# A change to a kernel

A Trainium2 kernel in raw Bass. Each change is traced through the code before it is run; then its result is given, and at the end why.

## The inputs

From the reference program:

~~~python
kernel_name = 'mk_gnn_preln_d2_gnn_r64_08cb88'
~~~

The reference program's inputs, by name, type and shape:

~~~text
x: float32 [10000, 512]
src: int32 [2500]
dst: int32 [2500]
edge_attr_20: float32 [2500, 20]
edge_attr_3: float32 [2500, 3]
edge_weight: float32 [2500]
L0_gnn_W_in2f_s: float32 [128, 128]
L0_gnn_W_in2f_v: float32 [128, 128]
L0_gnn_Wf1: float32 [20, 128]
L0_gnn_bf1: float32 [128]
L0_gnn_Wf2: float32 [128, 768]
L0_gnn_bf2: float32 [768]
L0_gnn_W1_s: float32 [256, 128]
L0_gnn_W1_v: float32 [256, 128]
L0_gnn_W2_s: float32 [128, 128]
L0_gnn_W2_v: float32 [128, 128]
L1_gnn_Wq: float32 [512, 512]
L1_gnn_bq: float32 [512]
L1_gnn_Wkv: float32 [1024, 512]
L1_gnn_bkv: float32 [1024]
L1_gnn_Wo: float32 [512, 512]
L1_gnn_bo: float32 [512]
~~~

## The kernel

This version passes the check below. Parts that the changes do not touch are left out, as marked.

~~~python
import math
import numpy as np
import concourse.bass as bass
from concourse import mybir
from contextlib import ExitStack
P = 128
N = 10000
E = 2500
D = 512
C = 128
H = 8
DH = D // H
NRBF = 20
NT = 20
EP = NT * P
G = P - 1
ROWS = EP + 1
KW = G * NT + 1
NHI = N // P + 1
Q = 4
NONE = N
NOROW = 30000
OFF = 20000
PEEL = 4
PEEL_A = 6
CH = 1024
FLAT = N * D // P
EPS = 1e-5
Y0 = 1.0 / math.sqrt(4.0 * math.pi)
Y1 = math.sqrt(3.0 / (4.0 * math.pi))
BIG = 3.0e38
H_SCALE = 2.0 ** 11
W_TOP = 2.0 ** 14
EXPONENT = 0x7F800000
ONE_OVER = 254 << 23
def wait(eng, sem, n):
    if isinstance(n, int) and n <= 0:
        return
    eng.wait_ge(sem, n)
def dma_count(t, b):
    return 8 * (t - b) + 16
def apart(eng, made, *values):
    for v in values:
        if not isinstance(v, int):
            eng.lower_val(v)
    eng.wait_ge(made, 8)
def real(t):
    return not isinstance(t, int) or 0 <= t < NT
def chunk_width(c):
    return FLAT - c * CH if isinstance(c, int) and c == 2 * NT - 1 else CH
def over_tiles(eng, lag, step, peel=PEEL):
    for tau in range(peel):
        step(tau, tau % 2)
    with eng.Fori(0, (NT - peel) // 2) as k:
        step(2 * k + peel, 0)
        step(2 * k + peel + 1, 1)
    for tau in range(NT, NT + lag):
        step(tau, tau % 2)
def gnn_kernel(nc, x, src_cols, edge_cols, f_t, rcut_cols, r_cols,
               w_s, w_v, wf1, bf1, wf2, bf2, w1s, w1v_t, w2s, w2v,
               wq, bq, wk, bk, wv, bv, wo, bo2, out,
               psort, skey, drec, table, x1c):
    f32 = mybir.dt.float32
    i32 = mybir.dt.int32
    bf16 = mybir.dt.bfloat16
    f16 = mybir.dt.float16
    MID = EP // 2
    ALU = mybir.AluOpType
    ACT = mybir.ActivationFunctionType
    AX = mybir.AxisListType
    RC, RF = 1.0 / math.sqrt(C), 1.0 / math.sqrt(2 * C)
    SC_A = Y0 * RC * RF
    SC_B = Y1 / math.sqrt(3.0) * RC * RF
    SC_C = Y1 * RC * RF * RC
    SC_D = Y0 * RC * RF * RC
    SC_S2 = RC
    SCALE = 1.0 / math.sqrt(DH)
    x_flat = x.rearrange("n d -> (n d)").rearrange("(p f) -> p f", p=P)
    out_flat = out.rearrange("n d -> (n d)").rearrange("(p f) -> p f", p=P)
    ctx = ExitStack()
    with ctx:
        def sb(name, shape, dt=f32):
            return ctx.enter_context(nc.sbuf_tensor(name, shape, dt))
        def pb(name, shape, dt=f32):
            return ctx.enter_context(nc.psum_tensor(name, shape, dt))
        def sem(name):
            return ctx.enter_context(nc.semaphore(name))
        def pair(name, shape, dt=f32):
            return [sb(f"{name}{b}", shape, dt) for b in range(2)]
        def sems(name):
            return [sem(f"{name}{b}") for b in range(2)]
        WT = sb("WT", [P, 4, EP])
        XO = sb("XO", [P, NT, D])
# ... lines 94 to 98 left out
        WA = sb("WA", [P, 4, 4, D])
        wq_sb, wk_sb, wv_sb, wo_sb = (WA[:, k] for k in range(4))
        early = WA[:, 3].rearrange("p k d -> p (k d)")
        w_s_sb, w_v_sb, w1v_t_sb, w1vt_b_sb, w2v_sb, wva, wvb = (early[:, k * C:(k + 1) * C] for k in range(7))
# ... lines 103 to 128 left out
        ident, upto, before = sb("ident", [P, P]), sb("upto", [P, P]), sb("before", [P, P])
# ... lines 130 to 143 left out
        M = pair("M", [P, 6, C])
        Pt = pair("Pt", [P, D])
        Dr = pair("Dr", [P, 3 * C])
        xg = pair("xg", [P, D])
        base = pair("base", [P, CH + 2 * H])
        qk, hs_o = sb("qk", [P, 2, D]), sb("hs_o", [P, 4, D])
        sz, se, sp = ([Dr[b][:, k * C:(k + 1) * C] for b in range(2)] for k in range(3))
# ... lines 151 to 199 left out
        spare = XO[:, 5:10, :].rearrange("p a d -> p (a d)")[:, 80:].bitcast(bf16)
        by_src = Sort("src", key_col_i[:, :], rank_s,
                      spare[:, EP:EP + NT * NHI].rearrange("p (t c) -> p t c", t=NT),
                      spare[:, 0:EP].rearrange("p (t c) -> p t c", t=NT),
                      free[0:NHI, 0:EP], key_row[0:NHI, :], M[0],
                      0, [hT[b][:, 0:Q * P // 2].bitcast(bf16) for b in range(2)], h)
        by_dst = Sort("dst", edge_i[:, :, 0], rank_d,
                      free[:, 2 * EP:2 * EP + NT * NHI // 2].bitcast(bf16).rearrange("p (t c) -> p t c", t=NT),
                      vw_f[:, :].bitcast(bf16).rearrange("p (t c) -> p t c", t=NT),
# ... lines 209 to 213 left out
        d_cols = sem("d_cols")
        d_wf, d_wl0, d_wl1 = sem("d_wf"), sem("d_wl0"), sem("d_wl1")
        d_init, d_bias = sem("d_init"), sem("d_bias")
        g_const = sem("g_const")
        v_const = sem("v_const")
        v_keys = sem("v_keys")
        v_unit, s_unit = sem("v_unit"), sem("s_unit")
        p_wv = sem("p_wv")
        p_pre, v_hid, s_soft, p_filt, s_filt, v_filt = (
            sem(n) for n in ("p_pre", "v_hid", "s_soft", "p_filt", "s_filt", "v_filt"))
        base_in, base_out, v_base, g_base = sems("base_in"), sems("base_out"), sem("v_base"), sem("g_base")
        a_x = sems("a_x")
        av_mom, as_std, av_nb, as_h, av_hd, ap_T, as_hT, ap_X, av_M, ap_O, as_D, as_S, av_P = (
# ... lines 227 to 232 left out
        b_x, b_P = sems("b_x"), sems("b_P")
        bv_mask, bv_carry, bp_cum, bp_st, bv_neg, bv_pos, bs_exp, bs_ln, bv_sp, bp_s2, bv_x1, bv_xo = (
            sem(n) for n in ("bv_mask", "bv_carry", "bp_cum", "bp_st", "bv_neg", "bv_pos", "bs_exp", "bs_ln",
                             "bv_sp", "bp_s2", "bv_x1", "bv_xo"))
        v_sorted = sem("v_sorted")
        b_x1c = sems("b_x1c")
# ... lines 239 to 243 left out
        (cv_stats, cv_mom, cs_std, cv_nb, cs_hd, cs_hs, cp_Td, cs_hTd, cv_hTd, cp_Ts, cs_hTs, cv_hTs,
         cp_q, cp_k, cp_v, cv_q, cv_k, cv_a, cp_aT, cs_aT, cv_fwd, cv_e, cp_E, cs_ex, cv_mask,
         cv_v, cv_carry, cv_vw, cp_cum, cv_den, cv_o, cp_oT, cs_oT, cp_y, cv_y, cg_y) = (
            sem("c_" + n) for n in (
                "stats mom std nb hd hs Td hTd_hi hTd_lo Ts hTs_hi hTs_lo q k v qs ks a aTp aTs fwd e E ex mask "
                "vs carry vw cum den o oTp oTs yp yv yg").split())
        def add_bias(eng, c, b, added):
            width = chunk_width(c)
            if not isinstance(c, int):
                apart(eng, g_const, dma_count(c, b))
            wait(eng, base_in[b], dma_count(c, b))
            k, w = max(width // D, 1), min(width, D)
            v = base[b][:, 0:width].rearrange("p (k d) -> p k d", k=k)
            eng.tensor_tensor(v, v, bo_rot[:, 0:w].unsqueeze(1).broadcast_to([P, k, w]), ALU.add)\
               .then_inc(added, 1)
        def high_rows(eng, s):
            for r in range(-(-NT // 8)):
                eng.wait_ge(s.p_turn, r + 1)
                w = min(8, NT - 8 * r) * P
                out, turned = s.hi_rows[:, 8 * P * r:8 * P * r + w], s.rows_bank[:, :].bitcast(bf16)[0:NHI, 0:w]
                if s is by_src:
                    eng.activation(out, turned, ACT.Copy).then_inc(s.s_turn, 1)
                else:
                    eng.tensor_copy(out, turned).then_inc(s.s_turn, 1)
        block = ctx.enter_context(nc.Block())
        @block.sync
        def _(sp_):
# ... lines 271 to 275 left out
            eng.dma_start(bf1_sb[:, :], bf1).then_inc(d_wf, 16)
            eng.dma_start(wf2_sb[:, :, :], wf2).then_inc(d_wf, 16)
            eng.dma_start(bf2_sb[:, :], bf2).then_inc(d_wf, 16)
            eng.dma_start(rcut[:, :], rcut_cols).then_inc(d_wl0, 16)
            eng.dma_start(r_sb[:, :, :], r_cols).then_inc(d_wl0, 16)
            for dst, src in ((w_s_sb, w_s), (w_v_sb, w_v), (w1v_t_sb, w1v_t[0]), (w1vt_b_sb, w1v_t[1]),
                             (w2s_sb, w2s), (w2v_sb, w2v)):
                eng.dma_start(dst[:, :], src).then_inc(d_wl0, 16)
            eng.dma_start(w1s_sb[:, :, :], w1s).then_inc(d_wl0, 16)
            eng.dma_start(bo_rot[:, :], bass.AP(bo2.tensor, 0, [[0, P // 8], [D // 8, 8], [1, D]]))\
               .then_inc(d_bias, 16)
            eng.wait_ge(g_const, 8)
            eng.dma_start(psort[0:1, :], zero_row[:, :]).then_inc(d_init, 16)
            eng.dma_start(skey[0:1, :], none_i[:, 0:1]).then_inc(d_init, 16)
            eng.dma_start(drec[0:1, :], none_i[:, :]).then_inc(d_init, 16)
            eng.dma_start(table.rearrange("(p f) one -> p (f one)", p=P), norow_i).then_inc(d_init, 16)
            for dst, src in ((bq_sb, bq), (bk_sb, bk), (bv_sb, bv), (bo_sb, bo2[:, 0:D])):
                eng.dma_start(dst[:, :], src.partition_broadcast(P)).then_inc(d_bias, 16)
            def sorted_columns(rows, w, s):
                with nc.allow_non_contiguous_dma(reason="columns of keys"):
                    for k, dst in enumerate((ko_i, kn_i)):
                        eng.dma_start(dst[:, :, 0:w], bass.AP(rows.tensor, w * k, [[w, P], [w * G, NT], [1, w]]))\
                           .then_inc(s, 16)
            def base_load(c, b):
                w = chunk_width(c)
                wait(eng, base_out[b], dma_count(c - 2, b))
                eng.dma_start(base[b][:, 0:w], x_flat[:, bass.ds(c * CH, w)]).then_inc(base_in[b], 16)
            def base_store(c, b, added, n):
                w = chunk_width(c)
                wait(eng, added, n)
                eng.dma_start(out_flat[:, bass.ds(c * CH, w)], base[b][:, 0:w]).then_inc(base_out[b], 16)
            def step_a(tau, b):
                if real(tau):
                    base_load(tau, b)
                if real(tau - 1):
                    base_store(tau - 1, 1 - b, v_base, tau)
                if isinstance(tau, int) and tau == 2:
                    eng.wait_ge(by_src.v_rank, NT // Q + 1)
                    eng.wait_ge(by_dst.v_rank, NT // Q + 1)
                    for dst, src in ((wq_sb, wq), (wk_sb, wk), (wv_sb, wv)):
                        eng.dma_start(dst, src).then_inc(d_wl1, 16)
                if isinstance(tau, int) and tau == PEEL_A + 5:
                    eng.wait_ge(g_skey, 16 * NT)
                    eng.wait_ge(v_hid, EP // D + 2)
                    eng.wait_ge(p_filt, 4 * EP // D)
                    sorted_columns(skey, 1, d_sk)
                    eng.dma_start(src_keys, bass.AP(skey.tensor, 0, [[0, P], [1, KW + 1]])).then_inc(d_sk, 16)
            over_tiles(eng, 2, step_a, PEEL_A + 6)
            for b in range(2):
                eng.wait_ge(a_scat[b], 8 * NT)
            def step_b(tau, b):
                if real(tau):
                    wait(eng, bp_st, tau - 1)
                    eng.dma_start(Pt[b][:, :], psort[bass.ds(G * tau, P), :]).then_inc(b_P[b], 16)
                if isinstance(tau, int) and tau == 1:
                    eng.wait_ge(v_sorted, 1)
                    for q in range(2):
                        eng.wait_ge(a_drec[q], 8 * NT)
                    sorted_columns(drec, 2, d_dk)
                    eng.dma_start(records,
                                  bass.AP(drec.tensor, 0, [[0, P], [1, 2 * (KW + 1)]])).then_inc(d_dk, 16)
                    eng.wait_ge(d_wl1, 48)
                    eng.dma_start(wo_sb, wo).then_inc(d_wl1, 16)
                if real(tau - 2):
                    base_load(tau - 2 + NT, b)
                    if not isinstance(tau, int) or tau > 2:
                        base_store(tau - 3 + NT, 1 - b, g_base, tau - 2)
                    wait(eng, bv_x1, tau - 1)
                    eng.dma_start(x1c[bass.ds(P * (tau - 2), P), :], XO[:, tau - 2, :]).then_inc(b_x1c[b], 16)
            over_tiles(eng, 2, step_b)
            base_store(2 * NT - 1, 1, g_base, NT)
            for b in range(2):
                eng.wait_ge(base_out[b], 16 * NT)
                eng.wait_ge(b_x1c[b], 8 * NT)
                eng.wait_ge(c_out[b], 8 * NT)
        @block.gpsimd
        def _(eng):
            eng.iota(dist[:, :], [[1, P]], base=0, channel_multiplier=-1,
                     allow_small_or_imprecise_dtypes=True).then_inc(g_const, 1)
            eng.memset(zero_row[:, :], 0.0).then_inc(g_const, 1)
            eng.memset(none_i[:, :], NONE).then_inc(g_const, 1)
            eng.memset(eps[:, :], EPS).then_inc(g_const, 1)
            eng.memset(half[:, :], 0.5).then_inc(g_const, 1)
            eng.memset(norow_i, NOROW).then_inc(g_const, 1)
            eng.iota(slot_i[:, :], [[P, NT]], base=0, channel_multiplier=1).then_inc(g_const, 1)
            eng.iota(lane[:, :], [[1, P]], base=0, channel_multiplier=0,
                     allow_small_or_imprecise_dtypes=True).then_inc(g_const, 1)
            def wait_apart(eng, s, n):
                if not isinstance(n, int):
                    apart(eng, g_const, n)
                wait(eng, s, n)
            def gather(dst, src, idx, rows, s):
                eng.indirect_dma_start(out=dst, out_offset=None, in_=src,
                                       in_offset=bass.IndirectOffsetOnAxis(ap=idx, axis=0),
                                       bounds_check=rows - 1, oob_is_err=False).then_inc(s, 16)
            def scatter(dst, idx, src, rows, s):
                eng.indirect_dma_start(out=dst, out_offset=bass.IndirectOffsetOnAxis(ap=idx, axis=0),
                                       in_=src, in_offset=None,
                                       bounds_check=rows - 1, oob_is_err=False).then_inc(s, 16)
            def pick(name, t, b, column, users):
                s = g_idx[name]
                for u_ in users:
                    wait_apart(eng, u_[b], dma_count(t - 2, b))
                eng.tensor_copy(idx[name][b][:, :], column[:, t] if len(column.shape) == 3
                                else column[:, bass.ds(t, 1)]).then_inc(s, 1)
                wait_apart(eng, s, t + 1)
                return idx[name][b][:, :]
            eng.wait_ge(v_keys, 1)
            for tau in range(2):
                gather(xg[tau][:, :], x, pick("xa", tau, tau, xidx, []), N, a_x[tau])
            eng.wait_ge(d_init, 64)
            for s in sorts:
                eng.wait_ge(s.v_rank, NT // Q + 1)
            def spread(tau, steps):
                if not isinstance(tau, int) or not 0 <= tau < steps:
                    return ()
                return range(NT * tau // steps, NT * (tau + 1) // steps)
            def step_a(tau, b):
                if real(tau) and not (isinstance(tau, int) and tau < 2):
                    wait_apart(eng, as_h, tau - 1)
                    gather(xg[b][:, :], x, pick("xa", tau, b, xidx, [a_x]), N, a_x[b])
                if real(tau - 5):
                    t = tau - 5
                    wait_apart(eng, av_P, t + 1)
                    wait_apart(eng, as_S, t + 1)
                    scatter(psort, pick("pa", t, 1 - b, rank_s, [a_scat]), Pt[1 - b][:, :], ROWS, a_scat[1 - b])
                if real(tau - 2):
                    scatter(drec, pick("ra", tau - 2, b, rank_d, [a_drec]),
                            pick("ea", tau - 2, b, edge_i, [a_drec]), ROWS, a_drec[b])
                for t in spread(tau - 2, PEEL_A + 2):
                    scatter(skey, rank_s[:, t:t + 1], key_col_i[:, t:t + 1], ROWS, g_skey)
            over_tiles(eng, 5, step_a, PEEL_A + 4)
            eng.wait_ge(d_bias, 80)
            eng.wait_ge(v_sorted, 1)
            def step_b(tau, b):
                if real(tau):
                    wait_apart(eng, bv_x1, tau - 1)
                    gather(xg[b][:, :], x, pick("xb", tau, b, sx_i, [b_x]), N, b_x[b])
                if real(tau - 2):
                    add_bias(eng, tau - 2 + NT, b, g_base)
                for t in spread(tau, PEEL_A + 2):
                    scatter(table, srow_i[:, t:t + 1], slot_i[:, t:t + 1], N, g_table)
            over_tiles(eng, 2, step_b, PEEL_A + 2)
            eng.wait_ge(v_sorted, 2)
            eng.wait_ge(g_table, 16 * NT)
            td, ts = (td0, td1), (ts0, ts1)
            def lookups(t, b):
                dst_rows = pick("xc", t, b, dx_i, [c_x, c_td])
                gather(xd[b][:, :], x, dst_rows, N, c_x[b])
                gather(td[b][:, :], table, dst_rows, N, c_td[b])
                gather(ts[b][:, :], table, pick("sc", t, b, ds_i, [c_ts]), N, c_ts[b])
            def updated(t, b):
                wait_apart(eng, c_x[b], dma_count(t, b))
                wait_apart(eng, c_td[b], dma_count(t, b))
                gather(xd[b][:, :], x1c, td[b][:, :], EP, c_xd[b])
                wait_apart(eng, c_ts[b], dma_count(t, b))
                gather(xg[b][:, :], x1c, ts[b][:, :], EP, c_xs[b])
            def step_c(tau, b):
                if real(tau - 1):
                    if isinstance(tau, int) and tau == 1:
                        for q in range(2):
                            eng.wait_ge(b_x1c[q], 8 * NT)
                    updated(tau - 1, 1 - b)
                if real(tau - 2):
                    t = tau - 2
                    wait_apart(eng, cv_y, t - 1)
                    wait_apart(eng, c_xd[b], dma_count(t, b))
                    eng.tensor_tensor(xb[b][:, :], xd[b][:, :], bo_sb[:, :], ALU.add).then_inc(cg_y, 1)
                if real(tau):
                    wait_apart(eng, cs_hs, tau - 1)
                    wait_apart(eng, cg_y, tau - 1)
                    lookups(tau, b)
                if isinstance(tau, int) and tau == 0:
                    for q in range(2):
                        eng.wait_ge(base_out[q], 16 * NT)
                        eng.memset(va[q][:, D:D + H], 1.0).then_inc(g_ones, 1)
                if real(tau - 4):
                    t = tau - 4
                    wait_apart(eng, cv_y, t + 1)
                    scatter(out, pick("oc", t, b, drow_i, [c_out]), y[b][:, :], N, c_out[b])
                if isinstance(tau, int) and 1 <= tau < PEEL:
                    if tau == 1:
                        eng.wait_ge(bv_xo, NT)
                    for t in range(NT):
                        if t % (PEEL - 1) == tau - 1:
                            scatter(out, srow_i[:, t:t + 1], XO[:, t, :], N, cg_src)
                    if tau == PEEL - 1:
                        eng.wait_ge(cg_src, 16 * NT)
            over_tiles(eng, 4, step_c)
            for b in range(2):
                eng.wait_ge(c_out[b], 8 * NT)
        @block.scalar
        def _(eng):
            eng.wait_ge(g_const, 8)
            def earlier(s, g):
                eng.wait_ge(s.p_hist, g + 1)
                w = Q if g < NT // Q - 1 else Q - 1
                last = eng.activation(s.earlier[:, (Q * g + 1) * P:(Q * g + 1 + w) * P],
                                      s.sums_bank[0:NHI, 0:w * P], ACT.Copy)
                if w < Q:
                    last = eng.activation(s.total, s.sums_bank[0:NHI, w * P:Q * P], ACT.Copy)
                last.then_inc(s.s_hist, 1)
            high_rows(eng, by_src)
            for g in range(NT // Q):
                for s in sorts:
                    earlier(s, g)
                if g == 0:
                    eng.wait_ge(v_hid, EP // D + 1)
                    eng.activation(fe[:, :], fe[:, :], ACT.Exp).then_inc(s_soft, 1)
                    eng.wait_ge(s_soft, 1)
                    eng.activation(fe[:, :], fe[:, :], ACT.Ln, bias=half[:, :], scale=0.5).then_inc(s_soft, 1)
            for c in range(EP // D):
                for k in (0, 2):
                    eng.wait_ge(p_filt, 4 * c + k + 1)
                    eng.activation(WT[:, k, c * D:(c + 1) * D], banks[4 + k][:, :], ACT.Identity,
                                   bias=bf2_sb[:, k:k + 1]).then_inc(s_filt, 1)
            eng.wait_ge(v_unit, 1)
            eng.activation(rn[:, :], rn2[:, :], ACT.Sqrt).then_inc(s_unit, 1)
            def step_a(tau, b):
                if isinstance(tau, int) and 3 <= tau < 6:
                    i, w = tau - 3, (wq_sb, wk_sb, wv_sb)[tau - 3]
                    eng.wait_ge(d_wl1, 48)
                    wait(eng, s_norm, i)
                    eng.activation(squares, w.rearrange("p k d -> p (k d)"), ACT.Square,
                                   accum_out=norm2[:, i:i + 1]).then_inc(s_norm, 1)
                if real(tau):
                    wait(eng, av_mom, 2 * (tau + 1))
                    eng.activation(std[b][:, 0:1], mv[b][:, 1:2], ACT.Sqrt, bias=eps[:, :]).then_inc(as_std, 1)
                    wait(eng, av_nb, 2 * (tau + 1))
                    wait(eng, ap_T, tau - 1)
                    eng.activation(h[b][:, :], xg[b][:, :], ACT.Relu, bias=nb[b][:, 0:1],
                                   scale=rstd[b][:, 0:1]).then_inc(as_h, 1)
                if real(tau - 1):
                    t, q = tau - 1, 1 - b
                    wait(eng, ap_T, t + 1)
                    wait(eng, ap_X, t - 1)
                    eng.activation(hT[q][:, 0:C], banks[1][:, 0:C], ACT.Copy)
                    eng.activation(hT[q][:, C:5 * C], banks[0][:, :], ACT.Copy).then_inc(as_hT, 1)
                if real(tau - 3):
                    t, q = tau - 3, 1 - b
                    apart(eng, g_const, t + 1, t - 1)
                    wait(eng, ap_O, t + 1)
                    wait(eng, av_P, t - 1)
                    eng.activation(Dr[q][:, :], banks[4][:, 0:3 * C], ACT.Copy,
                                   scale=rcut[:, bass.ds(t, 1)]).then_inc(as_D, 1)
                    apart(eng, g_const, dma_count(t - 2, q))
                    wait(eng, a_scat[q], dma_count(t - 2, q))
                    eng.activation(Pt[q][:, 0:C], banks[4][:, 3 * C:4 * C], ACT.Copy,
                                   scale=rcut[:, bass.ds(t, 1)]).then_inc(as_S, 1)
            over_tiles(eng, 3, step_a, PEEL_A)
            eng.wait_ge(p_norm, 1)
            eng.activation(norm[:, :], banks[7][:, 0:3], ACT.Sqrt).then_inc(s_norm, 1)
            eng.wait_ge(av_M, NT)
            eng.wait_ge(v_scale, 5)
            for i, w in enumerate((wq_sb, wk_sb, wv_sb)):
                eng.activation(w_parts[:, i, 0], w, ACT.Copy, scale=w_scale[:, i:i + 1]).then_inc(s_w, 1)
            def step_b(tau, b):
                if real(tau - 1):
                    t, q = tau - 1, 1 - b
                    wait(eng, bv_neg, t + 1)
                    eng.activation(se[q][:, :], se[q][:, :], ACT.Exp).then_inc(bs_exp, 1)
                    wait(eng, bs_exp, t + 1)
                    eng.activation(se[q][:, :], se[q][:, :], ACT.Ln, bias=half[:, :], scale=0.5)\
                       .then_inc(bs_ln, 1)
            over_tiles(eng, 2, step_b)
            def step_c(tau, b):
                if real(tau - 2):
# ... lines 543 to 566 left out
                if real(tau - 1):
                    t, q = tau - 1, 1 - b
                    wait(eng, cp_aT, t + 1)
                    wait(eng, cv_e, t - 1)
                    first = 0 if isinstance(t, int) and t == 0 else 1
                    eng.activation(aT[q][:, first:P], banks[5][0:H, first:P], ACT.Copy, scale=SCALE)\
                       .then_inc(cs_aT, 1)
            over_tiles(eng, 2, step_c)
        @block.tensor
        def _(eng):
# ... lines 577 to 582 left out
            def turn(s):
                eng.wait_ge(s.v_hot, 2)
                for r in range(-(-NT // 8)):
                    wait(eng, s.s_turn, r)
                    for t in range(8 * r, min(8 * r + 8, NT)):
                        last = eng.transpose(s.rows_bank[:, :].bitcast(bf16)[0:NHI, (t % 8) * P:(t % 8 + 1) * P],
                                             s.hi_hot[:, t, :], ident_b[:, :])
                    last.then_inc(s.p_turn, 1)
            def histogram(s, g):
                eng.wait_ge(s.v_hot, 3)
                wait(eng, s.s_hist, g)
                for j in range(Q):
                    o = s.sums_bank[0:NHI, j * P:(j + 1) * P]
                    for t in range(Q * g, Q * g + j + 1):
                        last = eng.matmul(o, s.hi_hot[:, t, :], s.lo_hot[:, t, :],
                                          start=(t == Q * g), stop=False)
                    last = eng.matmul(o, ident_h, s.earlier[:, Q * g * P:(Q * g + 1) * P], start=False, stop=True)
                last.then_inc(s.p_hist, 1)
            def starts(s):
                eng.wait_ge(s.v_first, 2)
                eng.wait_ge(v_const, 7)
                eng.matmul(s.sums_bank[0:NHI, P:P + 1], upto[0:NHI, 0:NHI], s.sum[:, :], start=True, stop=True)\
                   .then_inc(s.p_hist, 1)
            def same_high(s, r):
                wait(eng, s.v_same, r)
                eng.wait_ge(s.s_turn, -(-NT // 8))
                for t in range(Q * r, Q * r + Q):
                    rows = s.hi_rows[:, t * P:(t + 1) * P]
                    last = eng.matmul(s.rows_bank[:, (t % Q) * P:(t % Q + 1) * P], rows, rows, start=True, stop=True)
                last.then_inc(s.p_same, 1)
# ... lines 613 to 634 left out
            for c in range(EP // D):
                eng.wait_ge(v_hid, EP // D + 2)
                for k in range(4):
                    if c > 0:
                        eng.wait_ge(v_filt if k % 2 else s_filt, 2 * (c - 1) + k // 2 + 1)
                    eng.matmul(banks[4 + k][:, :], wf2_sb[:, k, :], fz[:, c * D:(c + 1) * D],
                               start=True, stop=True).then_inc(p_filt, 1)
# ... lines 642 to 653 left out
            def step_a(tau, b):
                if real(tau - 2):
                    t = tau - 2
                    wait(eng, as_hT, t + 1)
                    wait(eng, av_M, t)
                    eng.matmul(banks[3][:, 0:C], w_s_sb[:, :], hT[b][:, 0:C], start=True, stop=True)
                    eng.matmul(banks[2][:, :], w_v_sb[:, :], hT[b][:, C:5 * C], start=True, stop=True)\
                       .then_inc(ap_X, 1)
                if real(tau - 1):
                    t, q = tau - 1, 1 - b
                    wait(eng, as_h, t + 1)
                    wait(eng, as_hT, t)
                    eng.transpose(banks[1][:, 0:C], h[q][:, 0:C], ident[:, :])
                    hv = h[q][:, C:4 * C].rearrange("p (c i) -> p i c", i=3)
                    for i in range(3):
                        eng.transpose(banks[0][:, i * C:(i + 1) * C], hv[:, i, :], ident[:, :])
                    wait(eng, av_hd, t + 1)
                    eng.transpose(banks[0][:, 3 * C:4 * C], hd[q][:, :], ident[:, :]).then_inc(ap_T, 1)
                if real(tau - 3):
                    t, q = tau - 3, 1 - b
                    wait(eng, av_M, t + 1)
                    wait(eng, as_S, t)
                    wait(eng, av_P, t)
                    for i in range(3):
                        eng.matmul(banks[4][:, i * C:(i + 1) * C], M[q][:, 3 + i, :], wvb[:, :],
                                   start=True, stop=True)
                    eng.matmul(banks[4][:, 3 * C:4 * C], M[q][:, 0, :], w1s_sb[:, 0, :], start=True, stop=False)
                    eng.matmul(banks[4][:, 3 * C:4 * C], M[q][:, 1, :], w1s_sb[:, 1, :], start=False, stop=True)
                    eng.matmul(banks[5][:, 0:C], M[q][:, 2, :], wva[:, :], start=True, stop=True)\
                       .then_inc(ap_O, 1)
            over_tiles(eng, 3, step_a, PEEL_A)
            eng.wait_ge(s_norm, 3)
            eng.wait_ge(v_scale, 1)
            eng.matmul(banks[7][:, 0:3], ones, norm2[:, :], start=True, stop=True).then_inc(p_norm, 1)
            def step_b(tau, b):
                if real(tau - 1):
                    t, q = tau - 1, 1 - b
# ... lines 691 to 698 left out
                if real(tau - 2):
# ... lines 700 to 702 left out
                    eng.matmul(banks[3][:, 0:C], sp[b][:, :], w2s_sb[:, :], start=True, stop=True).then_inc(bp_s2, 1)
            over_tiles(eng, 2, step_b)
            eng.wait_ge(d_wl1, 64)
            eng.wait_ge(s_w, 3)
            eng.wait_ge(v_scale, 8)
            def project(bank, h_parts, w, s):
                parts = ((0, 0), (0, 1), (1, 0))
                for k in range(4):
                    for i, (a, c) in enumerate(parts):
                        last = eng.matmul(bank[:, :], h_parts[:, a, k * C:(k + 1) * C], w_parts[:, w, c, k, :],
                                          start=(k == 0 and i == 0), stop=(k == 3 and i == 2))
                last.then_inc(s, 1)
            def step_c(tau, b):
# ... lines 716 to 721 left out
                if real(tau - 2):
                    apart(eng, g_const, tau - 1)
                    wait(eng, cv_e, tau - 1)
                    wait(eng, cs_aT, tau - 1)
# ... lines 726 to 764 left out
                if real(tau - 2):
                    wait(eng, cs_oT, t2 + 1)
                    if not isinstance(t2, int) or t2 < NT - 1:
                        wait(eng, cv_carry, t2 + 2)
                    for k in range(4):
                        last = eng.matmul(banks[7][:, :], oT[b][:, k * C:(k + 1) * C], wo_sb[:, k, :],
                                          start=(k == 0), stop=(k == 3))
                    last.then_inc(cp_y, 1)
            over_tiles(eng, 2, step_c)
        @block.vector
        def _(eng):
            def by_tile(row):
                return row[:, :].rearrange("p (t e) -> p t e", t=NT)
            def link(ins, s, n):
                ins.then_inc(s, 1)
                wait(eng, s, n)
            eng.wait_ge(g_const, 8)
            eng.tensor_scalar(ident_b[:, :], dist[:, :], 0.0, None, ALU.is_equal).then_inc(v_const, 1)
            eng.tensor_scalar(ident[:, :], dist[:, :], 0.0, None, ALU.is_equal).then_inc(v_const, 1)
# ... lines 784 to 809 left out
            def same_before(s, r):
                eng.wait_ge(s.p_same, r + 1)
                wait(eng, s.p_rank, r - 1)
                eng.tensor_tensor(s.same_keys[r % 2].rearrange("p (t e) -> p t e", t=Q),
                                  s.rows_bank[:, :].rearrange("p (t e) -> p t e", t=Q),
                                  before[:, :].unsqueeze(1).broadcast_to([P, Q, P]), ALU.mult).then_inc(s.v_same, 1)
            def take_ranks(s, r):
                eng.wait_ge(s.p_rank, r + 1)
                p = s.looked_up[r % 2][:, :].rearrange("p (t e) -> p t e", t=Q)
                wait(eng, s.v_rank, r - 1)
                eng.tensor_tensor(p, s.sums_bank[:, :].rearrange("p (t e) -> p t e", t=Q),
                                  s.lo_hot[:, Q * r:Q * r + Q, :], ALU.mult).then_inc(s.v_prod, 1)
                eng.wait_ge(s.v_prod, r + 1)
                eng.tensor_reduce(s.count[:, Q * r:Q * r + Q], p, AX.X, ALU.add).then_inc(s.v_rank, 1)
# ... lines 824 to 866 left out
            eng.wait_ge(v_unit, 5)
            eng.wait_ge(d_bias, 80)
            def step_a(tau, b):
                if real(tau):
                    wait(eng, a_x[b], dma_count(tau, b))
                    eng.bn_stats(st[b][:, 0:6], xg[b][:, :]).then_inc(av_mom, 1)
                    apart(eng, g_const, 2 * tau + 1)
                    wait(eng, av_mom, 2 * tau + 1)
                    eng.bn_aggr(mv[b][:, 0:2], st[b][:, 0:6]).then_inc(av_mom, 1)
                if real(tau - 1):
                    t, q = tau - 1, 1 - b
                    wait(eng, as_h, t + 1)
                    wait(eng, ap_T, t - 1)
                    hv = h[q][:, C:4 * C].rearrange("p (c i) -> p i c", i=3)
                    eng.tensor_scalar(hd[q][:, :], hv[:, 0, :], u[:, t, 0:1], None, ALU.mult).then_inc(av_hdp, 1)
                    wait(eng, av_hdp, 2 * t + 1)
                    eng.scalar_tensor_tensor(hd[q][:, :], hv[:, 1, :], u[:, t, 1:2], hd[q][:, :],
                                             ALU.mult, ALU.add).then_inc(av_hdp, 1)
                    wait(eng, av_hdp, 2 * t + 2)
                    eng.scalar_tensor_tensor(hd[q][:, :], hv[:, 2, :], u[:, t, 2:3], hd[q][:, :],
                                             ALU.mult, ALU.add).then_inc(av_hd, 1)
                if real(tau - 4):
                    t = tau - 4
                    wait(eng, as_D, t + 1)
                    wait(eng, a_scat[b], dma_count(t - 2, b))
                    pv = Pt[b][:, C:4 * C].rearrange("p (c i) -> p i c", i=3)
                    for i in range(3):
                        last = eng.scalar_tensor_tensor(pv[:, i, :], banks[5][:, 0:C], ur[:, t, i:i + 1],
                                                        Dr[b][:, i * C:(i + 1) * C], ALU.mult, ALU.add)
                    last.then_inc(av_P, 1)
                if real(tau):
                    wait(eng, as_std, tau + 1)
                    eng.reciprocal(rstd[b][:, 0:1], std[b][:, 0:1]).then_inc(av_nb, 1)
                    wait(eng, av_nb, 2 * tau + 1)
                    eng.scalar_tensor_tensor(nb[b][:, 0:1], mv[b][:, 0:1], -1.0, rstd[b][:, 0:1],
                                             ALU.mult, ALU.mult).then_inc(av_nb, 1)
                if real(tau - 2):
                    t = tau - 2
                    wait(eng, ap_X, t + 1)
                    wait(eng, ap_O, t - 1)
                    w = [WT[:, k, bass.ds(P * t, P)] for k in range(4)]
                    stt = eng.scalar_tensor_tensor
                    stt(M[b][:, 0, :], banks[3][:, 0:C], SC_A, w[0], ALU.mult, ALU.mult)
                    stt(M[b][:, 2, :], banks[3][:, 0:C], SC_C, w[2], ALU.mult, ALU.mult)
                    stt(M[b][:, 1, :], banks[2][:, 3 * C:4 * C], SC_B, w[1], ALU.mult, ALU.mult)
                    stt(M[b][:, 3:6, :], banks[2][:, 0:3 * C].rearrange("p (i c) -> p i c", i=3), SC_D,
                        w[3].unsqueeze(1).broadcast_to([P, 3, C]), ALU.mult, ALU.mult).then_inc(av_M, 1)
                if real(tau):
                    add_bias(eng, tau, b, v_base)
            over_tiles(eng, 4, step_a, PEEL_A)
            eng.wait_ge(d_sk, 48)
            eng.tensor_copy(sk_f[:, :], src_keys)
            eng.tensor_copy(kn_f[:, :], kn_i[:, :, 0])
            eng.tensor_scalar(sx_i[:, :], ko_i[:, :, 0], float(N - 1), None, ALU.min)
            eng.tensor_copy(sk_c[:, :], ko_i[:, :, 0]).then_inc(bv_sk, 1)
            eng.wait_ge(bv_sk, 1)
            def last_rows(key_c, rows_i, s, n):
                eng.tensor_tensor(cont[:, :], key_c[:, :], kn_f[:, :], ALU.is_equal).then_inc(s, 1)
                eng.wait_ge(s, n)
                eng.scalar_tensor_tensor(cont[:, :], cont[:, :], float(OFF), key_c[:, :], ALU.mult, ALU.add)\
                   .then_inc(s, 1)
                eng.wait_ge(s, n + 1)
                eng.memset(cont[0:1, :], float(OFF)).then_inc(s, 1)
                eng.wait_ge(s, n + 2)
                eng.tensor_copy(rows_i[:, :], cont[:, :]).then_inc(s, 1)
                eng.wait_ge(s, n + 3)
            last_rows(sk_c, srow_i, bv_sk, 2)
            eng.nop().then_inc(v_sorted, 1)
            eng.wait_ge(s_norm, 3)
            eng.memset(ones, 1.0).then_inc(v_scale, 1)
            eng.wait_ge(s_norm, 4)
            eng.tensor_scalar(norm[:, :], norm[:, :], 1e-18, 1e18, ALU.max, ALU.min).then_inc(v_scale, 1)
            eng.wait_ge(v_scale, 2)
            eng.tensor_scalar(pow2[:, :], norm[:, :].bitcast(i32), EXPONENT, None, ALU.bitwise_and).then_inc(v_scale, 1)
            eng.wait_ge(v_scale, 3)
            eng.tensor_scalar(inv2[:, :], pow2[:, :], -1.0, float(ONE_OVER), ALU.mult, ALU.add).then_inc(v_scale, 1)
            eng.wait_ge(v_scale, 4)
            eng.tensor_scalar(descale[:, :], pow2[:, :].bitcast(f32), 1.0 / (W_TOP * H_SCALE), None, ALU.mult)
            eng.tensor_scalar(w_scale[:, :], inv2[:, :].bitcast(f32), W_TOP, None, ALU.mult).then_inc(v_scale, 1)
            eng.wait_ge(v_scale, 5)
            for i, w in enumerate((wq_sb, wk_sb, wv_sb)):
                eng.wait_ge(s_w, i + 1)
                eng.scalar_tensor_tensor(w_parts[:, i, 1], w, w_scale[:, i:i + 1], w_parts[:, i, 0],
                                         ALU.mult, ALU.subtract).then_inc(v_scale, 1)
            def masks(t, b, keys, col, s):
                eng.scalar_tensor_tensor(mask[b][:, 1:P], keys[:, bass.ds(G * t + 1, G)], col[:, bass.ds(t, 1)],
                                         upto[:, 1:P], ALU.is_equal, ALU.mult)
                eng.tensor_scalar(mask[b][:, 0:1], keys[:, bass.ds(G * t + G, 1)], col[:, bass.ds(t, 1)], None,
                                  ALU.is_equal).then_inc(s, 1)
            def dst_records():
                eng.wait_ge(d_dk, 48)
                rec = records.rearrange("p (e two) -> p e two", two=2)
                eng.tensor_copy(dk_f[:, :], rec[:, :, 0])
                eng.tensor_copy(kn_f[:, :], kn_i[:, :, 0])
                eng.tensor_scalar(dx_i[:, :], ko_i[:, :, 0], float(N - 1), None, ALU.min)
                eng.tensor_scalar(ds_i[:, :], ko_i[:, :, 1], float(N - 1), None, ALU.min)
                eng.tensor_copy(dk_c[:, :], ko_i[:, :, 0]).then_inc(bv_sk, 1)
                eng.wait_ge(bv_sk, 6)
                last_rows(dk_c, drow_i, bv_sk, 7)
                eng.nop().then_inc(v_sorted, 1)
            def step_b(tau, b):
                if isinstance(tau, int) and tau == PEEL - 1:
                    dst_records()
                if real(tau - 1) and (not isinstance(tau, int) or tau - 1 > 0):
                    t, q = tau - 1, 1 - b
                    wait(eng, b_P[q], dma_count(t, q))
# ... lines 973 to 999 left out
                if real(tau - 4):
                    t = tau - 4
                    wait(eng, b_x1c[b], dma_count(t, b))
                    eng.tensor_tensor(XO[:, t, :], XO[:, t, :], bo_sb[:, :], ALU.add).then_inc(bv_xo, 1)
            over_tiles(eng, 4, step_b)
            def step_c(tau, b):
                if real(tau - 2):
                    t = tau - 2
                    wait(eng, cs_aT, t + 1)
                    if not isinstance(t, int) or t > 0:
                        eng.tensor_copy(aT[b][:, 0:1], mT[1 - b][:, P - 1:P]).then_inc(cv_fwd, 1)
                    else:
                        eng.nop().then_inc(cv_fwd, 1)
                    wait(eng, cv_fwd, 4 * t + 1)
# ... lines 1014 to 1031 left out
                if real(tau):
# ... lines 1033 to 1035 left out
                    eng.bn_stats(st[b][:, 6:12], xg[b][:, :]).then_inc(cv_stats, 2)
                    apart(eng, g_const, 2 * (tau + 1))
                    wait(eng, cv_stats, 2 * (tau + 1))
                    eng.bn_aggr(mv[b][:, 0:2], st[b][:, 0:6])
# ... lines 1040 to 1050 left out
                if real(tau):
# ... lines 1052 to 1054 left out
                    eng.scalar_tensor_tensor(nb[b][:, :], mv[b][:, 0:4:2], -1.0, rstd[b][:, :],
                                             ALU.mult, ALU.mult).then_inc(cv_nb, 1)
                if isinstance(tau, int) and tau == 0:
                    eng.tensor_tensor(same[:, 1:KW + 1], dk_f[0:H, 1:KW + 1], dk_f[0:H, 0:KW], ALU.is_equal)
                    eng.memset(same[:, 0:1], 0.0).then_inc(bv_sk, 1)
# ... lines 1060 to 1094 left out
                if real(tau - 1):
                    wait(eng, cp_v, t + 1)
                    eng.scalar_tensor_tensor(va[q][:, 0:D], banks[3][:, :], descale[:, 2:3], bv_sb[:, :],
                                             ALU.mult, ALU.add).then_inc(cv_v, 1)
                    if not isinstance(t, int) or t > 0:
                        wait(eng, cv_v, t + 1)
                        eng.tensor_copy(va[q][0:1, 0:D], banks[4][0:1, :])
                        eng.tensor_copy(va[q][0:1, D:D + H], banks[7][0:1, 0:H]).then_inc(cv_carry, 1)
                    else:
                        eng.nop().then_inc(cv_carry, 1)
                if real(tau):
                    wait(eng, cs_hTs, tau + 1)
                    eng.scalar_tensor_tensor(hTs[b][:, 1], banks[0][:, :], H_SCALE, hTs[b][:, 0],
                                             ALU.mult, ALU.subtract).then_inc(cv_hTs, 1)
            over_tiles(eng, 3, step_c, PEEL_A)
def _tiles(a, fill):
    rest = np.full((EP - E,) + a.shape[1:], fill, a.dtype)
    a = np.concatenate([a, rest]).reshape((NT, P) + a.shape[1:])
    return np.ascontiguousarray(np.swapaxes(a, 0, 1))
def _blocks(w):
    return np.ascontiguousarray(w.T.reshape(4, C, D).transpose(1, 0, 2))
def kernel(**inputs):
    import concourse.bacc as _bacc
    from concourse.bass_utils import run_bass_kernel_spmd as _run
    a = {k: np.asarray(v) for k, v in inputs.items()}
    src, dst = a["src"], a["dst"]
    l0 = {k[len("L0_gnn_"):]: v for k, v in a.items() if k.startswith("L0_gnn_")}
    l1 = {k[len("L1_gnn_"):]: v for k, v in a.items() if k.startswith("L1_gnn_")}
    w_kv = l1["Wkv"].reshape(H, 2, DH, D)
    b_kv = l1["bkv"].reshape(H, 2, DH)
    order = [
        ("x", a["x"]),
        ("src_cols", _tiles(src, NONE)), ("edge_cols", _tiles(np.stack([dst, src], 1), NONE)),
        ("f_t", np.ascontiguousarray(np.concatenate(
            [a["edge_attr_20"], np.zeros((EP - E, NRBF), a["edge_attr_20"].dtype)]).T)),
# ... lines 1130 to 1136 left out
        ("w2s", l0["W2_s"]), ("w2v", l0["W2_v"]),
        ("wq", _blocks(l1["Wq"])), ("bq", l1["bq"].reshape(1, D)),
        ("wk", _blocks(w_kv[:, 0].reshape(D, D))), ("bk", b_kv[:, 0].reshape(1, D)),
        ("wv", _blocks(w_kv[:, 1].reshape(D, D))), ("bv", b_kv[:, 1].reshape(1, D)),
        ("wo", _blocks(l1["Wo"])), ("bo2", np.concatenate([l1["bo"], l1["bo"]]).reshape(1, 2 * D)),
    ]
    nc = _bacc.Bacc("TRN2", target_bir_lowering=False, num_devices=1)
    arrays, args = {}, {}
    for name, v in order:
        v = np.ascontiguousarray(v)
        arrays[name + "_dram"] = v
        args[name] = nc.dram_tensor(name + "_dram", v.shape, mybir.dt.from_np(v.dtype), kind="ExternalInput").ap()
    f32, i32 = mybir.dt.float32, mybir.dt.int32
    args["out"] = nc.dram_tensor("out_dram", (N, D), f32, kind="ExternalOutput").ap()
    for name, shape, dt in (("psort", (ROWS, D), f32), ("skey", (ROWS, 1), i32), ("drec", (ROWS, 2), i32),
                            ("table", (P * 80, 1), i32), ("x1c", (EP, D), f32)):
        args[name] = nc.dram_tensor(name + "_scratch", shape, dt).ap()
    gnn_kernel(nc, **args)
    r = _run(nc, [arrays], core_ids=[0])
    return r.results[0]["out_dram"]
~~~

## The check

Each version is built for the chip and then run in the instruction-level simulator with its race detector on. The run must end, and the outputs must be finite and agree with the reference within bounds. A version can fail by a data race, a semaphore race, a deadlock, NaN or inf, wrong values, a read of memory that it has not written, or a refusal by the build. The simulator fills memory that was never written with NaN and refuses most reads of bytes that still belong to an earlier tile.

## Change 1, to the kernel above

~~~diff
--- before.py
+++ after.py
@@ -25,6 +25,9 @@
 PEEL_A = 6
 CH = 1024
 FLAT = N * D // P
+NCH = -(-FLAT // CH)
+FIRST = 14
+REST = NCH - FIRST - NT
 EPS = 1e-5
 Y0 = 1.0 / math.sqrt(4.0 * math.pi)
 Y1 = math.sqrt(3.0 / (4.0 * math.pi))
@@ -47,7 +50,7 @@
 def real(t):
     return not isinstance(t, int) or 0 <= t < NT
 def chunk_width(c):
-    return FLAT - c * CH if isinstance(c, int) and c == 2 * NT - 1 else CH
+    return FLAT - c * CH if isinstance(c, int) and c == NCH - 1 else CH
 def over_tiles(eng, lag, step, peel=PEEL):
     for tau in range(peel):
         step(tau, tau % 2)
@@ -304,16 +307,25 @@
                 w = chunk_width(c)
                 wait(eng, added, n)
                 eng.dma_start(out_flat[:, bass.ds(c * CH, w)], base[b][:, 0:w]).then_inc(base_out[b], 16)
+            base_load(0, 0)
+            base_load(1, 1)
+            base_store(0, 0, g_base, 1)
+            with eng.Fori(0, (FIRST - 2) // 2) as k:
+                for b in range(2):
+                    base_load(2 * k + 2 + b, b)
+                    base_store(2 * k + 1 + b, 1 - b, g_base, 2 * k + 2 + b)
             def step_a(tau, b):
                 if real(tau):
-                    base_load(tau, b)
-                if real(tau - 1):
-                    base_store(tau - 1, 1 - b, v_base, tau)
-                if isinstance(tau, int) and tau == 2:
+                    base_load(FIRST + tau, b)
+                if isinstance(tau, int) and tau == 0:
+                    base_store(FIRST - 1, 1, g_base, FIRST)
+                elif real(tau - 1):
+                    base_store(FIRST + tau - 1, 1 - b, v_base, tau)
+                if isinstance(tau, int) and tau in (2, 4, 6):
                     eng.wait_ge(by_src.v_rank, NT // Q + 1)
                     eng.wait_ge(by_dst.v_rank, NT // Q + 1)
-                    for dst, src in ((wq_sb, wq), (wk_sb, wk), (wv_sb, wv)):
-                        eng.dma_start(dst, src).then_inc(d_wl1, 16)
+                    dst, src = ((wq_sb, wq), (wk_sb, wk), (wv_sb, wv))[tau // 2 - 1]
+                    eng.dma_start(dst, src).then_inc(d_wl1, 16)
                 if isinstance(tau, int) and tau == PEEL_A + 5:
                     eng.wait_ge(g_skey, 16 * NT)
                     eng.wait_ge(v_hid, EP // D + 2)
@@ -336,16 +348,19 @@
                                   bass.AP(drec.tensor, 0, [[0, P], [1, 2 * (KW + 1)]])).then_inc(d_dk, 16)
                     eng.wait_ge(d_wl1, 48)
                     eng.dma_start(wo_sb, wo).then_inc(d_wl1, 16)
-                if real(tau - 2):
-                    base_load(tau - 2 + NT, b)
-                    if not isinstance(tau, int) or tau > 2:
-                        base_store(tau - 3 + NT, 1 - b, g_base, tau - 2)
+                if isinstance(tau, int) and 0 <= tau - 2 < REST:
+                    base_load(FIRST + NT + tau - 2, b)
+                if isinstance(tau, int) and 0 <= tau - 3 < REST:
+                    base_store(FIRST + NT + tau - 3, 1 - b, g_base, FIRST + tau - 2)
+                if real(tau - 2):
+                    if not isinstance(tau, int):
+                        apart(eng, g_const, tau - 1, tau - 3)
                     wait(eng, bv_x1, tau - 1)
+                    wait(eng, bv_xo, tau - 3)
                     eng.dma_start(x1c[bass.ds(P * (tau - 2), P), :], XO[:, tau - 2, :]).then_inc(b_x1c[b], 16)
-            over_tiles(eng, 2, step_b)
-            base_store(2 * NT - 1, 1, g_base, NT)
+            over_tiles(eng, 2, step_b, REST + 4)
             for b in range(2):
-                eng.wait_ge(base_out[b], 16 * NT)
+                eng.wait_ge(base_out[b], 8 * NCH)
                 eng.wait_ge(b_x1c[b], 8 * NT)
                 eng.wait_ge(c_out[b], 8 * NT)
         @block.gpsimd
@@ -384,6 +399,10 @@
             for tau in range(2):
                 gather(xg[tau][:, :], x, pick("xa", tau, tau, xidx, []), N, a_x[tau])
             eng.wait_ge(d_init, 64)
+            eng.wait_ge(d_bias, 80)
+            with eng.Fori(0, FIRST // 2) as k:
+                for b in range(2):
+                    add_bias(eng, 2 * k + b, b, g_base)
             for s in sorts:
                 eng.wait_ge(s.v_rank, NT // Q + 1)
             def spread(tau, steps):
@@ -411,8 +430,8 @@
                 if real(tau):
                     wait_apart(eng, bv_x1, tau - 1)
                     gather(xg[b][:, :], x, pick("xb", tau, b, sx_i, [b_x]), N, b_x[b])
-                if real(tau - 2):
-                    add_bias(eng, tau - 2 + NT, b, g_base)
+                if isinstance(tau, int) and 0 <= tau - 2 < REST:
+                    add_bias(eng, FIRST + NT + tau - 2, b, g_base)
                 for t in spread(tau, PEEL_A + 2):
                     scatter(table, srow_i[:, t:t + 1], slot_i[:, t:t + 1], N, g_table)
             over_tiles(eng, 2, step_b, PEEL_A + 2)
@@ -447,7 +466,7 @@
                     lookups(tau, b)
                 if isinstance(tau, int) and tau == 0:
                     for q in range(2):
-                        eng.wait_ge(base_out[q], 16 * NT)
+                        eng.wait_ge(base_out[q], 8 * NCH)
                         eng.memset(va[q][:, D:D + H], 1.0).then_inc(g_ones, 1)
                 if real(tau - 4):
                     t = tau - 4
@@ -492,8 +511,8 @@
             eng.wait_ge(v_unit, 1)
             eng.activation(rn[:, :], rn2[:, :], ACT.Sqrt).then_inc(s_unit, 1)
             def step_a(tau, b):
-                if isinstance(tau, int) and 3 <= tau < 6:
-                    i, w = tau - 3, (wq_sb, wk_sb, wv_sb)[tau - 3]
+                if isinstance(tau, int) and 0 <= tau - NT < 3:
+                    i, w = tau - NT, (wq_sb, wk_sb, wv_sb)[tau - NT]
                     eng.wait_ge(d_wl1, 48)
                     wait(eng, s_norm, i)
                     eng.activation(squares, w.rearrange("p k d -> p (k d)"), ACT.Square,
@@ -912,7 +931,7 @@
                     stt(M[b][:, 3:6, :], banks[2][:, 0:3 * C].rearrange("p (i c) -> p i c", i=3), SC_D,
                         w[3].unsqueeze(1).broadcast_to([P, 3, C]), ALU.mult, ALU.mult).then_inc(av_M, 1)
                 if real(tau):
-                    add_bias(eng, tau, b, v_base)
+                    add_bias(eng, FIRST + tau, b, v_base)
             over_tiles(eng, 4, step_a, PEEL_A)
             eng.wait_ge(d_sk, 48)
             eng.tensor_copy(sk_f[:, :], src_keys)
~~~

### Trace

1. Hunks in order.
 - Constants: NCH = ceil(40000/1024) = 40, FIRST = 14, REST = 6. `chunk_width` tests c == NCH-1.
 - Sync: a preamble moves chunks 0..13 with `g_base`. step_a takes chunks 14..33 with `v_base`. wq, wk and wv load at tau 2, 4, 6 (`d_wl1`).
 - Sync step_b: chunks 34..39 in a peel of 10, a new wait on `bv_xo`, and final counts of 8*NCH.
 - Gpsimd: `d_bias` wait, a 14-chunk loop of `add_bias`, six more in step_b, and a `base_out` count.
 - Scalar: the three Square activations move from tau 3..5 to tau 20..22 (`squares`, `norm2`, `s_norm`).
 - Vector: `add_bias(eng, FIRST + tau, b, v_base)`.

2. Constants. 2*NT-1 = 39 = NCH-1, so the short chunk is the same, of width 40000-39936 = 64. 14+20+6 = 40 covers every chunk. 8*NCH = 320 = 16*NT, 20 stores per parity.

3. Do the sync preamble counts hold? `base_load(0,0)` waits dma_count(-2,0) = 0 and skips. `base_load(1,1)` waits 8*(-2)+16 = 0 and skips.
 - Store 0 waits g_base 1.
 - k=0: load 2 waits base_out[0] >= 16; store 1 waits g_base 2; load 3 waits base_out[1] >= 16; store 2 waits g_base 3.
 - k=3: loads 8 and 9 wait 64 each; stores 7 and 8 wait g_base 8 and 9.
 - k=5: load 12 waits base_out[0] >= 96 (stores 0..10 even, six of them), store 11 waits 12, load 13 waits 96, store 12 waits 13.
 Every value equals what has been issued, and only one store per parity is in flight. The Trainium skill's DMA page says two DMAs in flight on one semaphore make intermediate counts meaningless; here each parity has one, so the full count names the DMA.

4. Handover to step_a. tau=0: load 14 waits base_out[0] >= 112, seven even stores 0..12; store 13 from base[1] waits g_base 14. tau=1: load 15 waits base_out[1] >= 112; store 14 from base[0] waits v_base 1. tau=10: load 24, store 23 from base[1], v_base 10. tau=20: store 33 from base[1], v_base 20. The parity is kept because FIRST is even.

5. step_b on sync. tau=2: load 34 waits dma_count(32,0) = 272, 17 stores, correct. tau=3: load 35, store 34 waits g_base 15. tau=7: load 39 (width 64, the index is an int), store 38 waits 19. tau=8: store 39 from base[1] waits 20. Peel 10 covers tau=8, and (20-10)//2 = 5 loop trips give tau 10..19. The final store is thus not lost.

6. Gpsimd and Vector adds. Gpsimd loop k=0..6 waits base_in[b] >= dma_count(2k+b,b) = 16k+16, then increments g_base: chunk c makes c+1. Loop chunks are non-int, so width CH, right for all below 39. Vector chunk 14 waits base_in[0] >= 128, eight even loads. Gpsimd step_b tau=2..7 makes chunks 34..39 inside its peel of 8, g_base 15..20. Can the two engines touch one buffer together? Chunk 14 loads only after chunk 12 was stored, and that store waited g_base 13; chunk 34 loads only after store 32. Closed by the `base_out` waits.
 Operands are SBUF `base` and `bo_rot`, legal on Gpsimd. `bo_rot` is written by one of five 16-increments on `d_bias`; the wait for 80 closes the read.

7. Does the earlier Gpsimd work hang something? Before its loop it waits v_keys, d_init 64 and d_bias 80. Sync issues all those DMAs before the preamble, itself waiting only on g_const. Gpsimd then needs loads that Sync issues on stores that need only g_base. Vector step_a tau=0 needs chunk 14, which follows. The rank waits come after on both queues and no printed rank instruction waits on Gpsimd. No cycle.

8. Was `base` perhaps someone's workspace in the setup? The old code loaded chunk 0 and 1 with no wait at all, so those bytes were already overwritten at the start. Later loads hit the same bytes.

9. Weight loads. wq at tau 2, wk at 4, wv at 6, all inside the peel of 12 and each after both rank waits. All consumers wait d_wl1 >= 48, the full sum. wo is issued in step_b after 48, so 48 stays unambiguous.

10. The x1c stores. The removed chunk traffic in the loop used to pace them. Could stores t and t+2 now share b_x1c in flight? Store t = tau-2 waits bv_xo >= t-1, meaning adds 0..t-2 are done, and the add of t-2 waited `b_x1c[b]` for store t-2. The pair is ordered. tau=4: bv_xo 1; tau=12: 9; tau=21: 18.
 Cycle? Add tau-4 is in Vector step tau, which needs x1c store tau-4 (Sync step tau-2) and P of tau-1. Sync issued both before waiting. Vector's dst_records at tau 3 needs DMAs of Sync tau 1. Tail: bv_xo 18 is made at Vector tau 21, which exists through lag 4. The middle of Vector step_b is left out and is not guessed at.
 In the loop, `apart(eng, g_const, tau - 1, tau - 3)` lowers both values; g_const ends at exactly 8, so it passes.

11. Gpsimd versus Sync in step_b. Sync tau=3 store 34 waits the Gpsimd add of step 2, which first needs bv_x1 1. That needs only P tiles and gathers issued by steps up to 2 or the start of 3, since Sync issues Pt first. tau=8 waits Gpsimd step 7, needing bv_x1 6, likewise behind available tiles. No hang.

12. Scalar norms. tau 20,21,22 are the tail ints of lag 3, so three Squares, s_norm 1..3. The `wait(eng, s_norm, i)` skips at i=0. PE waits s_norm 3 after its step_a, then banks[7]; Scalar waits p_norm after its own loop; Vector waits s_norm 3 before `ones`. d_wl1 48 needs Sync only to tau 6. No cycle.
 wq..wv stay intact until then: the printed writer of WA, wo, goes to index 3.

13. Does `squares`, now written late, meet another late writer? Its definition is in omitted lines. Vector now writes `sk_f`, `cont` and Sync writes `src_keys` without waiting s_norm. Vector's XO writes in step_b come after its s_w waits, which follow s_norm 4 on Scalar, so an XO home would be ordered ahead of them. WT would also be ordered, behind the last `WT` reads only by av_M; Scalar tau=20 runs before the explicit av_M wait. Printed lines show no overlap, and a WT home would have collided already at the old tau 3. This remains the one unclosed place.

14. Weighing. The chunk pipeline, counts, handovers and the x1c pacing close by printed lines. The riskiest new access is the late `squares` write, ordered against `ones` by `eng.wait_ge(s_norm, 3)`, its aliasing unseen; a data race there is the alternative. The forecast is a pass.

Verdict before the run: it passes the check (chance of passing: 79 in 100).

### Result

The version passed the check.

## Why change 1 passed

A near version failed with a semaphore race:

~~~text
SemaphoreRace: SP (I-363) increments semaphore 193:b_x1c1 from 144 to 160 and is not ordered after DVE (I-3882)'s wait for it >= 144, which can be met by SP (I-357) (incremented it to 144) and also by this update: on hardware the wait may pass after either.
~~~

From that version to this one:

~~~diff
--- before.py
+++ after.py
@@ -354,5 +354,8 @@
                     base_store(FIRST + NT + tau - 3, 1 - b, g_base, FIRST + tau - 2)
                 if real(tau - 2):
+                    if not isinstance(tau, int):
+                        apart(eng, g_const, tau - 1, tau - 3)
                     wait(eng, bv_x1, tau - 1)
+                    wait(eng, bv_xo, tau - 3)
                     eng.dma_start(x1c[bass.ds(P * (tau - 2), P), :], XO[:, tau - 2, :]).then_inc(b_x1c[b], 16)
             over_tiles(eng, 2, step_b, REST + 4)
~~~

The weak point is the `x1c` stores on `b_x1c[b]`. The change takes `base_load` and `base_store` out of the looped part of Sync's `step_b`, so printed chunk waits no longer pace the stores there. Store t = tau - 2 waits `bv_x1` t + 1, which says XO[t] is computed. It does not say that Vector's add of t - 2 has passed its wait on the same semaphore.

The near version's message shows this. For t = 17, Vector waits dma_count(17, 1) = 144. Store 19 raises `b_x1c1` from 144 to 160 and was not ordered after that wait. The two versions differ by `wait(eng, bv_xo, tau - 3)` and the `apart` before it. At tau = 21 the wait asks for 18, so adds 0 to 17 are done, and add 17 had already waited for 144.

The rule is the message's: an increment must be ordered after any wait that it could also meet, or after the increments that the wait counted. The DMA skill page gives the chip side: two DMAs in flight on one semaphore make a partial count meaningless.

The `bv_x1` wait and the store also stand in the passing kernel. No printed line there orders store t after add t - 2. The left-out lines of Vector's `step_b` are the same in the near version that failed, so they alone cannot have done it; what kept the earlier kernel free of the report, perhaps the order that the chunk waits gave, is not shown (not run).

The chunk counts also close: 14 + 20 + 6 = 40 chunks, and 8 * 40 = 320 per parity.

The trace in hindsight. Step 10 decided it: it asked whether stores t and t+2 could share `b_x1c`, and its counts 1, 9 and 18 recount correctly. Steps 3 to 6 also recount.

Step 13 is false in "WT would also be ordered": the last WT reads are for t = 19, in Vector step 21, and no printed wait puts Scalar's Square at tau = 20 after them. The same step admits that it "runs before the explicit av_M wait".

Step 13 also rested on left-out lines for the home of `squares`; the pass settles that the simulator reported no race there. Step 10 left Vector's omitted `step_b` lines open, and the pass shows no hang from them in the simulator.

To carry over. When chunk traffic is taken out of a loop that also issues DMAs on a two-slot semaphore, check that each DMA is ordered after the consumer's wait for the previous DMA on that semaphore, or after the increments which that wait counts; a wait that the data is ready does not show this.
